# Two-layer hybrid network: Mamba scans, attention, FFNs and top-1 experts

A Trainium2 kernel in Tile, and a series of changes to it. Each change is traced through the code, then its result is given.

The kernel takes four batches of 512 tokens through a Mamba block, attention, a gated FFN, a ternary-weight FFN, a second Mamba block and a top-1 expert layer. Each batch is cut into Python generators such as `front0`, `scan0`, `first`, `dense`, `front1`, `scan1` and `second`, and `issue` interleaves them by due time, so that a scan of one batch is traced beside a front and an attention of others. TensorE writes PSUM through three `mm` slots, two `b_n` slots and one `y` slot; VectorE, ScalarE and GpSimd do the scans, norms, activations and products from PSUM and from SBUF tiles in the pools `const`, `tok`, `feat`, `scan` and `small`. Tile derives the data waits from tile accesses and slot reuse. A few `self.behind(...)` blocks add an issue-order edge behind an earlier instruction on the same engine.

## The inputs

The reference program's inputs, by name, type and shape:

~~~text
L0_attn_x: float32 [4, 512, 128]
L0_attn_norm_m_w: float32 [128]
L0_attn_in_proj_w: float32 [512, 128]
L0_attn_conv_w: float32 [256, 1, 4]
L0_attn_conv_b: float32 [256]
L0_attn_x_proj_w: float32 [33, 256]
L0_attn_dt_w: float32 [256, 1]
L0_attn_dt_b: float32 [256]
L0_attn_A_log: float32 [256, 16]
L0_attn_D_skip: float32 [256]
L0_attn_out_proj_w: float32 [128, 256]
L0_attn_norm_attn_w: float32 [128]
L0_attn_q_w: float32 [128, 128]
L0_attn_k_w: float32 [64, 128]
L0_attn_v_w: float32 [64, 128]
L0_attn_o_w: float32 [128, 128]
L0_attn_norm_ffn_w: float32 [128]
L0_attn_gate_w: float32 [341, 128]
L0_attn_up_w: float32 [341, 128]
L0_attn_down_w: float32 [128, 341]
L0_ffn_W_fc: float32 [512, 128]
L0_ffn_ln_w: float32 [512]
L0_ffn_ln_b: float32 [512]
L0_ffn_W_proj: float32 [128, 512]
L1_attn_W_in: float32 [128, 512]
L1_attn_conv_w: float32 [4, 1, 256]
L1_attn_conv_b: float32 [256]
L1_attn_W_x: float32 [256, 96]
L1_attn_W_dt: float32 [64, 256]
L1_attn_b_dt: float32 [256]
L1_attn_A_log: float32 [256, 16]
L1_attn_D: float32 [256]
L1_attn_W_out: float32 [256, 128]
L1_ffn_router_w: float32 [128, 8]
L1_ffn_router_b: float32 [8]
L1_ffn_w1: float32 [8, 128, 1024]
L1_ffn_w2: float32 [8, 512, 128]
~~~

## The kernel

This version passes the check below.

~~~python
from contextlib import ExitStack, nullcontext
import concourse.bass as bass
import concourse.tile as tile
from concourse import mybir
from concourse._compat import with_exitstack
from concourse.masks import make_causal_mask, make_identity
F32 = mybir.dt.float32
I32 = mybir.dt.int32
BF16 = mybir.dt.bfloat16
U32 = mybir.dt.uint32
AF = mybir.ActivationFunctionType
ALU = mybir.AluOpType
AX = mybir.AxisListType
PSUM = bass.MemoryType.PSUM
DRAM = bass.MemoryType.DRAM
P = 128
B, T, D = 4, 512, 128
NT = T // P
INNER, NB = 256, 2
NS, KC = 16, 4
DTR1 = 64
HEADS, HD = 4, 32
FFN = 341
FCH = [(0, 128), (128, 128), (256, 85)]
HID, NHC = 512, 4
E, EF = 8, 512
NX = NT + E - 1
WX = 2 * EF + (EF // P) * D
NG = 2
SCALE = HD ** -0.5
NEG = -1e30
_WIDTHS = [
    ("norm_m", 1), ("norm_a", 1), ("norm_f", 1),
    ("cb0", NB), ("db0", NB), ("al0", NB * NS), ("ds0", NB),
    ("lnw", NHC), ("lnb", NHC),
    ("cb1", NB), ("db1", NB), ("al1", NB * NS), ("ds1", NB),
]
COLS, _at = {}, 0
for _n, _w in _WIDTHS:
    COLS[_n] = (_at, _w)
    _at += _w
NV = _at
class Net:
    def __init__(self, ctx, tc, a, out):
        self.tc, self.nc, self.a, self.out = tc, tc.nc, a, out
        pool = lambda name, bufs, **k: ctx.enter_context(tc.tile_pool(name=name, bufs=bufs, **k))
        self.const = pool("const", 1)
        self.tok = pool("tok", 2)
        self.feat = pool("feat", 2)
        self.scan = pool("scan", 2)
        self.small = pool("small", 2)
        self.p_mm = pool("p_mm", 3, space=PSUM)
        self.p_b = pool("p_b", 2, space=PSUM)
        self.p_y = pool("p_y", 1, space=PSUM)
        self.dram = pool("dram", 2, space=DRAM)
        self.x = [None] * B
    def c(self, name, shape, dtype=F32):
        return self.const.tile(shape, dtype, tag=name, name=name)
    def t4(self, name, bufs=None):
        return self.tok.tile([P, NT, D], F32, tag=name, name=name, bufs=bufs)
    def ft(self, name, shape, bufs=None, tag=None):
        return self.feat.tile(shape, F32, tag=tag or name, name=name, bufs=bufs)
    def big(self, name, shape):
        return self.ft(name, shape, tag="big")
    def behind(self, ins):
        return nullcontext() if ins is None else self.tc.issue_after(ins.ins)
    def mm(self, name):
        return self.p_mm.tile([P, T], F32, tag="mm", name=name)
    def mm4(self, name):
        return self.p_mm.tile([P, NT, D], F32, tag="mm", name=name)
    def sm(self, name, shape, bufs=None):
        return self.small.tile(shape, F32, tag=name, name=name, bufs=bufs)
    def vec(self, name):
        at, w = COLS[name]
        return self.vecs[:, at:at + w]
    def load(self, name, shape, view=None):
        t = self.c(f"w_{name}", shape)
        self.nc.sync.dma_start(out=t, in_=self.a[name] if view is None else view)
        return t
    def rows(self, name, chunks):
        w = self.a[name].shape[1]
        return self.load(name, [P, chunks, w], self.a[name].rearrange("(c p) n -> p c n", p=P))
    def setup(self):
        nc = self.nc
        self.load_x(0)
        self.vecs = self.load("vecs", [P, NV])
        self.taps, self.wz, self.step, self.wbc, self.neg_a = [], [], [], [], []
        self.projections(0, "in_proj_t", 1)
        self.ident = self.c("ident", [P, P])
        make_identity(nc, self.ident)
        self.causal = self.c("causal", [P, P])
        make_causal_mask(nc, self.causal, mask_val=NEG)
        self.nhalf = self.c("nhalf", [P, NT])
        nc.gpsimd.memset(self.nhalf, -0.5)
        self.ones = self.c("ones", [P, P])
        nc.gpsimd.memset(self.ones, 1.0)
        self.index = self.c("index", [P, NT, E])
        nc.gpsimd.iota(
            self.index, pattern=[[0, NT], [1, E]], base=-E, channel_multiplier=0,
            allow_small_or_imprecise_dtypes=True,
        )
        for layer in range(2):
            na = self.c(f"nega{layer}", [P, NB * NS])
            nc.scalar.activation(na, self.vec(f"al{layer}"), AF.Exp)
            nc.vector.tensor_scalar(na, na, -1.0, None, ALU.mult)
            self.neg_a.append(na)
        pick = self.c("pick", [96, NS])
        nc.vector.tensor_tensor(pick, self.ident[:96, 0:NS], self.ident[:96, 32:32 + NS], ALU.add)
        nc.vector.tensor_tensor(pick, pick, self.ident[:96, 64:64 + NS], ALU.add)
        self.sel = self.c("sel", [96, NS, P], BF16)
        nc.vector.tensor_copy(self.sel, pick.unsqueeze(2).to_broadcast([96, NS, P]))
        self.xpad = []
        for k in range(2):
            t = self.c(f"xpad{k}", [P, KC - 1 + T])
            nc.gpsimd.memset(t[:, 0:KC - 1], 0.0)
            self.xpad.append(t)
        self.decay = []
        for k in range(3):
            t = self.c(f"decay{k}", [P, NG, T])
            nc.gpsimd.memset(t[:, :, 0:1], 0.0)
            self.decay.append(t)
        self.wout0 = self.rows("out_proj_t", NB)
        for b in range(1, B):
            self.load_x(b)
        self.wq = self.load("q_t", [D, D])
        self.wk = self.c("w_k_rep", [D, HEADS, HD])
        kt = self.a["k_t"]
        for h in range(HEADS):
            g = h // 2
            nc.sync.dma_start(out=self.wk[:, h, :], in_=kt[:, g * HD:(g + 1) * HD])
        self.wv = self.load("v_t", [D, 2 * HD])
        self.wo = self.load("o_t", [D, D])
        self.wg = self.load("gate_t", [D, FFN])
        self.wu = self.load("up_t", [D, FFN])
        self.wd = self.c("w_down", [P, len(FCH), D])
        for i, (f0, fn) in enumerate(FCH):
            nc.sync.dma_start(out=self.wd[:fn, i, :], in_=self.a["down_t"][f0:f0 + fn, :])
        raw = self.big("raw_fc", [D, HID])
        nc.sync.dma_start(out=raw, in_=self.a["fc_t"])
        self.wfc = self.ternary("fc", raw, [D, HID])
        raw = self.big("raw_pr", [P, NHC, D])
        nc.sync.dma_start(out=raw, in_=self.a["proj_t"].rearrange("(c p) n -> p c n", p=P))
        self.wpr = self.ternary("pr", raw, [P, NHC, D])
        self.projections(1, "win1", DTR1)
        self.wout1 = self.rows("wout1", NB)
        self.wr = self.load("router_w", [D, E])
        self.br = self.load("router_b", [P, E], self.a["router_b"].partition_broadcast(P))
        self.before = self.c("before", [P, P], BF16)
        nc.gpsimd.memset(self.before, 1.0)
        nc.gpsimd.affine_select(
            out=self.before, in_=self.before, pattern=[[1, P]], compare_op=ALU.is_gt,
            fill=0.0, base=0, channel_multiplier=-1,
        )
        self.ones_b = self.c("ones_b", [P, P], BF16)
        nc.gpsimd.memset(self.ones_b, 1.0)
        self.steps_k = self.c("steps_k", [P, E, NT])
        nc.gpsimd.iota(
            self.steps_k, pattern=[[0, E], [P, NT]], base=0, channel_multiplier=0,
            allow_small_or_imprecise_dtypes=True,
        )
        self.slot = self.c("slot", [P, NX, E])
        nc.gpsimd.iota(
            self.slot, pattern=[[1, NX], [0, E]], base=0, channel_multiplier=0,
            allow_small_or_imprecise_dtypes=True,
        )
        zero = self.big("zero", [P, NX, D])
        nc.gpsimd.memset(zero, 0.0)
        self.sorted = []
        for k in range(2):
            d = self.dram.tile([NX * P, D], F32, tag=f"sorted{k}", name=f"sorted{k}", bufs=1)
            nc.sync.dma_start(out=d.rearrange("(j p) d -> p j d", p=P), in_=zero)
            self.sorted.append(d)
    def projections(self, layer, win, dtr):
        nc = self.nc
        self.wz.append(self.load(f"z{layer}", [D, INNER], self.a[win][:, INNER:]))
        wx = self.ft("raw_in", [D, INNER], tag="pr", bufs=4)
        nc.sync.dma_start(out=wx, in_=self.a[win][:, :INNER])
        row = self.big("raw_cw", [P, KC, INNER])
        nc.sync.dma_start(
            out=row.rearrange("p k n -> p (k n)"), in_=self.a["cw_rows"][layer].partition_broadcast(P)
        )
        w = self.c(f"taps{layer}", [P, KC, INNER])
        nc.vector.tensor_tensor(w, row, wx.unsqueeze(1).to_broadcast([P, KC, INNER]), ALU.mult)
        self.taps.append(w)
        bc = self.ft("raw_bc", [P, NB, 2 * NS], tag="qT", bufs=1)
        nc.sync.dma_start(out=bc, in_=self.a[f"bc{layer}"].rearrange("(c p) n -> p c n", p=P))
        w = self.c(f"wbc{layer}", [P, NB, P])
        nc.gpsimd.memset(w, 0.0)
        for k in range(3):
            nc.gpsimd.tensor_copy(w[:, :, 32 * k:32 * k + NS], bc[:, :, 0:NS])
        nc.gpsimd.tensor_copy(w[:, :, 96:96 + NS], bc[:, :, NS:2 * NS])
        self.wbc.append(w)
        down = self.ft("raw_down", [DTR1, INNER], tag="pr", bufs=4)
        up = self.ft("raw_up", [DTR1, INNER], tag="pr", bufs=4)
        nc.sync.dma_start(out=down[:dtr], in_=self.a[f"down{layer}"])
        nc.sync.dma_start(out=up[:dtr], in_=self.a[f"up{layer}"])
        ps = self.mm("step_ps").rearrange("p (c n) -> p c n", c=NB)
        for c in range(NB):
            nc.tensor.matmul(
                ps[:, c, :], lhsT=down[:dtr, c * P:(c + 1) * P], rhs=up[:dtr], start=True, stop=True
            )
        w = self.c(f"step{layer}", [P, NB, INNER])
        nc.scalar.copy(w, ps)
        self.step.append(w)
    def ternary(self, name, raw, shape):
        nc = self.nc
        col = self.c(f"abs_{name}", [P, 1])
        nc.vector.tensor_reduce(
            col, raw, AX.X if len(shape) == 2 else AX.XY, ALU.add, apply_absolute_value=True
        )
        ps = self.mm(f"abs_ps_{name}")
        nc.tensor.matmul(ps[:, 0:1], lhsT=self.ones, rhs=col, start=True, stop=True)
        thr = self.c(f"thr_{name}", [P, 1])
        nc.vector.tensor_scalar(thr, ps[:, 0:1], 0.5 / (D * HID), 0.5e-6, ALU.mult, ALU.add)
        nthr = self.c(f"nthr_{name}", [P, 1])
        nc.vector.tensor_scalar(nthr, thr, -1.0, None, ALU.mult)
        low = self.big(f"low_{name}", shape)
        nc.vector.tensor_scalar(low, raw, nthr, None, ALU.is_lt)
        w = self.c(f"tern_{name}", shape)
        nc.vector.scalar_tensor_tensor(w, raw, thr, low, ALU.is_gt, ALU.subtract)
        return w
    def load_x(self, b):
        self.x[b] = self.tok.tile([P, NT, D], F32, tag="x", name=f"x_{b}", bufs=B)
        self.nc.sync.dma_start(out=self.x[b], in_=self.a["x"][b].rearrange("(t p) d -> p t d", p=P))
    def rstd(self, name, var, eps):
        nc = self.nc
        ve = self.sm("ve", [P, NT], bufs=4)
        nc.gpsimd.tensor_scalar(ve, var, eps, None, ALU.add)
        r = self.sm("r", [P, NT], bufs=4)
        nc.gpsimd.tensor_tensor(r, ve, self.nhalf, ALU.pow)
        return r
    def moments(self, name, parts):
        nc = self.nc
        mv = self.sm("mv", [P, NT, 2], bufs=4)
        for t, part in enumerate(parts):
            st = self.sm("st", [P, 6], bufs=4)
            nc.vector.bn_stats(st, part)
            nc.vector.bn_aggr(mv[:, t, :], st)
        return mv
    def layernorm(self, name, x):
        nc = self.nc
        mv = self.moments(name, [x[:, t, :] for t in range(NT)])
        r = self.rstd(name, mv[:, :, 1], 1e-5)
        y = self.t4("h", bufs=4) if name == "in" else self.t4("ln")
        for t in range(NT):
            nc.vector.tensor_scalar(
                y[:, t, :], x[:, t, :], mv[:, t, 0:1], r[:, t:t + 1], ALU.subtract, ALU.mult
            )
        return y
    def rmsnorm(self, name, x):
        nc = self.nc
        ss = self.sm("ss", [P, NT], bufs=4)
        y = self.t4("ln")
        for t in range(NT):
            nc.scalar.activation(y[:, t, :], x[:, t, :], AF.Square, scale=D ** -0.5, accum_out=ss[:, t:t + 1])
        r = self.rstd(name, ss, 1e-6)
        for t in range(NT):
            nc.vector.tensor_scalar(y[:, t, :], x[:, t, :], r[:, t:t + 1], None, ALU.mult)
        return y
    def transposed(self, x, scale=None, to=None):
        nc = self.nc
        ps = self.mm("tp")
        for t in range(NT):
            nc.tensor.transpose(ps[:, t * P:(t + 1) * P], x[:, t, :], self.ident)
        y = self.ft("xT", [P, T]) if to is None else to
        if scale is None:
            nc.scalar.copy(y, ps)
        else:
            nc.scalar.activation(y, ps, AF.Identity, scale=scale)
        return y
    def front(self, b, layer, x, scale=None):
        nc = self.nc
        cb, db = (self.vec(f"{n}{layer}") for n in ("cb", "db"))
        taps, wz, step = self.taps[layer], self.wz[layer], self.step[layer]
        xpad = self.xpad[self.fronts % 2]
        self.fronts += 1
        xT = self.transposed(x, scale, to=xpad[:, KC - 1:])
        yield
        xs = self.ft("xs", [P, NB, T])
        for c in range(NB):
            ps = self.mm("conv_ps")
            for k in range(KC):
                nc.tensor.matmul(
                    ps, lhsT=taps[:, k, c * P:(c + 1) * P], rhs=xpad[:, k:k + T],
                    start=(k == 0), stop=(k == KC - 1),
                )
            nc.scalar.activation(xs[:, c, :], ps, AF.Silu, bias=cb[:, c:c + 1])
            yield
        sz = self.ft("sz", [P, NB, T])
        for c in range(NB):
            ps = self.mm("z_ps")
            nc.tensor.matmul(
                ps, lhsT=wz[:, c * P:(c + 1) * P], rhs=xT, start=True, stop=True
            )
            nc.scalar.activation(sz[:, c, :], ps, AF.Silu)
        yield
        ps = self.mm("bc_ps")
        for c in range(NB):
            nc.tensor.matmul(
                ps, lhsT=self.wbc[layer][:, c, :], rhs=xs[:, c, :], start=(c == 0), stop=(c == NB - 1)
            )
        crow = self.ft("crow", [P, T], tag="f", bufs=5)
        nc.scalar.copy(crow[96:96 + NS, :], ps[96:96 + NS, :])
        cd = self.dram.tile([NS, T], F32, tag="cd", name="cd")
        nc.sync.dma_start(out=cd, in_=crow[96:96 + NS, :])
        parts = self.feat.tile([96, T], BF16, tag="parts", name="parts")
        rest = self.ft("rest", [96, T], tag="f", bufs=5)
        nc.scalar.copy(parts, ps[0:96, :])
        for lo, hi in ((32, 64), (64, 96)):
            nc.vector.tensor_tensor(rest[lo:hi, :], ps[lo:hi, :], parts[lo:hi, :], ALU.subtract)
            nc.vector.tensor_copy(parts[lo:hi, :], rest[lo:hi, :])
        nc.vector.tensor_tensor(parts[64:96, :], rest[64:96, :], parts[64:96, :], ALU.subtract)
        yield
        delta = self.ft("delta", [P, NB, T])
        du = self.ft("du", [P, NB, T])
        half = []
        for c in range(NB):
            v, e = self.ft("sp_v", [P, T], tag="f", bufs=5), self.ft("sp_e", [P, T], tag="f", bufs=5)
            ps = self.mm("dl_ps")
            for i in range(NB):
                nc.tensor.matmul(
                    ps, lhsT=step[:, i, c * P:(c + 1) * P], rhs=xs[:, i, :],
                    start=(i == 0), stop=(i == NB - 1),
                )
            nc.scalar.activation(v, ps, AF.Identity, bias=db[:, c:c + 1])
            nc.scalar.activation(e, ps, AF.Abs, bias=db[:, c:c + 1])
            half.append((v, e))
        yield
        for c, (v, e) in enumerate(half):
            nc.scalar.activation(e, e, AF.Exp, scale=-1.0)
        for c, (v, e) in enumerate(half):
            ln = self.ft("sp_l", [P, T], tag="f", bufs=5)
            nc.scalar.activation(ln, e, AF.Ln, bias=1.0)
            nc.vector.scalar_tensor_tensor(v, v, 0.0, e, ALU.max, ALU.add)
            nc.gpsimd.tensor_tensor(ln, ln, e, ALU.subtract)
            nc.vector.scalar_tensor_tensor(e, e, -0.5, e, ALU.mult, ALU.mult)
            nc.vector.scalar_tensor_tensor(ln, ln, 0.0, e, ALU.min, ALU.max)
            nc.gpsimd.tensor_tensor(delta[:, c, :], v, ln, ALU.add)
            nc.gpsimd.tensor_tensor(du[:, c, :], delta[:, c, :], xs[:, c, :], ALU.mult)
            yield
        self.m[b] = xs, sz, delta, du, parts, cd
    def scan_states(self, b, layer):
        nc = self.nc
        xs, sz, delta, du, parts, cd = self.m[b]
        ds, neg_a = self.vec(f"ds{layer}"), self.neg_a[layer]
        jobs = [(c, n) for c in range(NB) for n in range(0, NS, NG)]
        fed = {}
        def feed(k):
            c, n = jobs[k]
            b_n = self.p_b.tile([P, NG, T], F32, tag="b_n", name="b_n")
            for i in range(NG):
                nc.tensor.matmul(b_n[:, i, :], lhsT=self.sel[:, n + i, :], rhs=parts, start=True, stop=True)
            da = self.decay[k % 3]
            for i in range(NG):
                nc.scalar.activation(
                    da[:, i, 1:], delta[:, c, 1:], AF.Exp,
                    scale=neg_a[:, c * NS + n + i:c * NS + n + i + 1],
                )
            rep = self.scan.tile([P, NG, T], F32, tag="rep", name="rep", bufs=3)
            nc.sync.dma_start(
                out=rep.rearrange("p n t -> p (n t)"),
                in_=cd[n:n + NG, :].rearrange("n t -> (n t)").partition_broadcast(P),
            )
            fed[k] = b_n, da, rep
        def drain(k):
            c, n = jobs[k]
            if n == 0:
                y[c] = self.p_y.tile([P, T], F32, tag="y", name="y")
            hs = done[k]
            for i in range(NG):
                nc.tensor.matmul(
                    y[c], lhsT=self.ident, rhs=hs[:, i, :],
                    start=(n + i == 0), stop=(n + i == NS - 1),
                )
            if n + NG == NS:
                nc.vector.scalar_tensor_tensor(
                    xs[:, c, :], xs[:, c, :], ds[:, c:c + 1], y[c], ALU.mult, ALU.add
                )
        y, done = {}, {}
        feed(0)
        for k, (c, n) in enumerate(jobs):
            if k + 1 < len(jobs):
                feed(k + 1)
            b_n, da, rep = fed.pop(k)
            nc.vector.tensor_tensor(
                b_n, b_n, du[:, c, :].unsqueeze(1).to_broadcast([P, NG, T]), ALU.mult
            )
            hs = self.scan.tile([P, NG, T], F32, tag="hs", name="hs", bufs=4)
            nc.vector.tensor_tensor_scan(
                hs.rearrange("p n t -> p (n t)"), da.rearrange("p n t -> p (n t)"),
                b_n.rearrange("p n t -> p (n t)"), 0.0, ALU.mult, ALU.add,
            )
            nc.gpsimd.tensor_tensor(hs, hs, rep, ALU.mult)
            done[k] = hs
            if k >= 2:
                drain(k - 2)
            yield
        drain(len(jobs) - 2)
        drain(len(jobs) - 1)
    def back(self, b, layer):
        nc = self.nc
        xs, sz = self.m[b][:2]
        wout = self.wout0 if layer == 0 else self.wout1
        nc.gpsimd.tensor_tensor(xs, xs, sz, ALU.mult)
        po = self.mm4("out_ps")
        for t in range(NT):
            for c in range(NB):
                nc.tensor.matmul(
                    po[:, t, :], lhsT=xs[:, c, t * P:(t + 1) * P], rhs=wout[:, c, :],
                    start=(c == 0), stop=(c == NB - 1),
                )
        return po
    def front0(self, b):
        with self.behind(self.backs.get(self.fronts - 2)):
            self.h[b] = self.layernorm("in", self.x[b])
        x = self.rmsnorm("m", self.h[b])
        yield
        yield from self.front(b, 0, x, self.vec("norm_m"))
    def scan0(self, b):
        yield from self.scan_states(b, 0)
    def back0(self, b):
        h = self.h[b]
        self.backs[len(self.backs)] = self.nc.vector.tensor_tensor(h, h, self.back(b, 0), ALU.add)
    def attention(self, b):
        nc = self.nc
        h = self.h[b]
        with self.behind(self.last_head):
            x = self.rmsnorm("a", h)
        xT = self.transposed(x, self.vec("norm_a"))
        qT = self.ft("qT", [P, T], bufs=1)
        ps = self.mm("q_ps")
        nc.tensor.matmul(ps, lhsT=self.wq, rhs=xT, start=True, stop=True)
        nc.scalar.mul(qT, ps, SCALE)
        kT = self.ft("kT", [P, T], bufs=1)
        ps = self.mm("k_ps")
        nc.tensor.matmul(ps, lhsT=self.wk.rearrange("p h d -> p (h d)"), rhs=xT, start=True, stop=True)
        nc.scalar.copy(kT, ps)
        v = self.ft("v", [P, NT, 2 * HD], bufs=1)
        ps = self.mm4("v_ps")
        for t in range(NT):
            nc.tensor.matmul(
                ps[:, t, :2 * HD], lhsT=xT[:, t * P:(t + 1) * P], rhs=self.wv, start=True, stop=True
            )
        nc.scalar.copy(v, ps[:, :, :2 * HD])
        yield
        oT = qT
        turned = [None] * NT
        for hd in range(HEADS):
            hp = slice(hd * HD, (hd + 1) * HD)
            probs = []
            for i in range(NT):
                nk = (i + 1) * P
                ps = self.mm("s_ps")
                with self.behind(turned[i]):
                    nc.tensor.matmul(
                        ps[:, :nk], lhsT=qT[hp, i * P:nk], rhs=kT[hp, :nk], start=True, stop=True
                    )
                nc.vector.tensor_tensor(ps[:, i * P:nk], ps[:, i * P:nk], self.causal, ALU.add)
                nm = self.sm("nm", [P, 1], bufs=4)
                nc.vector.tensor_reduce(nm, ps[:, :nk], AX.X, ALU.max, negate=True)
                pr = self.ft("pr", [P, T], bufs=4)
                s = self.sm("s", [P, 1], bufs=4)
                nc.scalar.activation(pr[:, :nk], ps[:, :nk], AF.Exp, bias=nm, accum_out=s)
                rs = self.sm("rs", [P, 1], bufs=4)
                nc.vector.reciprocal(rs, s)
                nc.vector.tensor_scalar(pr[:, :nk], pr[:, :nk], rs, None, ALU.mult)
                probs.append(pr)
                yield
            po = self.mm("o_ps")
            for j in range(NT):
                w = (NT - j) * P
                tp = self.mm("tp")
                for i in range(j, NT):
                    turned[j] = nc.tensor.transpose(
                        tp[:, (i - j) * P:(i - j + 1) * P], probs[i][:, j * P:(j + 1) * P], self.ident
                    )
                pT = self.ft("pT", [P, T])
                nc.scalar.copy(pT[:, :w], tp[:, :w])
                g = hd // 2
                nc.tensor.matmul(
                    po[hp, j * P:], lhsT=v[:, j, g * HD:(g + 1) * HD], rhs=pT[:, :w],
                    start=(j == 0), stop=(j == NT - 1),
                )
                yield
            self.last_head = nc.scalar.copy(oT[hp, :], po[hp, :])
        ps = self.mm4("oproj_ps")
        for t in range(NT):
            nc.tensor.matmul(
                ps[:, t, :], lhsT=oT[:, t * P:(t + 1) * P], rhs=self.wo, start=True, stop=True
            )
        nc.vector.tensor_tensor(h, h, ps, ALU.add)
    def ffn(self, b):
        nc = self.nc
        h = self.h[b]
        xT = self.transposed(self.rmsnorm("f", h), self.vec("norm_f"))
        hT = self.big("hT", [P, len(FCH), T])
        for i, (f0, fn) in enumerate(FCH):
            pg = self.mm("gate_ps")
            nc.tensor.matmul(pg[:fn, :], lhsT=self.wg[:, f0:f0 + fn], rhs=xT, start=True, stop=True)
            pu = self.mm("up_ps")
            nc.tensor.matmul(pu[:fn, :], lhsT=self.wu[:, f0:f0 + fn], rhs=xT, start=True, stop=True)
            sg = self.ft("sg", [P, T], bufs=1)
            nc.scalar.activation(sg[:fn, :], pg[:fn, :], AF.Silu)
            nc.vector.tensor_tensor(hT[:fn, i, :], sg[:fn, :], pu[:fn, :], ALU.mult)
        yield
        ps = self.mm4("down_ps")
        for t in range(NT):
            for i, (f0, fn) in enumerate(FCH):
                nc.tensor.matmul(
                    ps[:, t, :], lhsT=hT[:fn, i, t * P:(t + 1) * P], rhs=self.wd[:fn, i, :],
                    start=(i == 0), stop=(i == len(FCH) - 1),
                )
        nc.vector.tensor_tensor(h, h, ps, ALU.add)
        nc.gpsimd.tensor_tensor(self.x[b], self.x[b], h, ALU.add)
        yield
    def bitffn(self, b):
        nc = self.nc
        xT = self.transposed(self.layernorm("b", self.x[b]))
        g = self.big("gelu", [P, NT, HID])
        for t in range(NT):
            ps = self.mm("fc_ps")
            nc.tensor.matmul(ps, lhsT=xT[:, t * P:(t + 1) * P], rhs=self.wfc, start=True, stop=True)
            nc.scalar.activation(g[:, t, :], ps, AF.Gelu)
        yield
        mv = self.moments("h", [g[:, t, :] for t in range(NT)])
        r = self.rstd("h", mv[:, :, 1], 1e-5)
        for t in range(NT):
            nc.vector.tensor_scalar(
                g[:, t, :], g[:, t, :], mv[:, t, 0:1], r[:, t:t + 1], ALU.subtract, ALU.mult
            )
        gT = self.big("geluT", [P, NHC, T])
        lw, lb = self.vec("lnw"), self.vec("lnb")
        for c in range(NHC):
            tp = self.mm("tp")
            for t in range(NT):
                nc.tensor.transpose(tp[:, t * P:(t + 1) * P], g[:, t, c * P:(c + 1) * P], self.ident)
            nc.scalar.activation(
                gT[:, c, :], tp, AF.Identity, scale=lw[:, c:c + 1], bias=lb[:, c:c + 1]
            )
            yield
        ps = self.mm4("proj_ps")
        for t in range(NT):
            for c in range(NHC):
                nc.tensor.matmul(
                    ps[:, t, :], lhsT=gT[:, c, t * P:(t + 1) * P], rhs=self.wpr[:, c, :],
                    start=(c == 0), stop=(c == NHC - 1),
                )
        nc.vector.tensor_tensor(self.x[b], self.x[b], ps, ALU.add)
    def front1(self, b):
        with self.behind(self.backs.get(self.fronts - 2)):
            x = self.layernorm("s", self.x[b])
        yield
        yield from self.front(b, 1, x)
    def scan1(self, b):
        yield from self.scan_states(b, 1)
    def back1(self, b):
        x = self.x[b]
        self.backs[len(self.backs)] = self.nc.vector.tensor_tensor(x, x, self.back(b, 1), ALU.add)
    def experts(self, b):
        nc = self.nc
        ln = self.layernorm("e", self.x[b])
        xT = self.transposed(ln)
        ps = self.mm4("router_ps")
        for t in range(NT):
            nc.tensor.matmul(
                ps[:, t, :E], lhsT=xT[:, t * P:(t + 1) * P], rhs=self.wr, start=True, stop=True
            )
        lg = self.sm("lg", [P, NT, E])
        nc.vector.tensor_tensor(lg, ps[:, :, :E], self.br.unsqueeze(1).to_broadcast([P, NT, E]), ALU.add)
        mx = self.sm("mx", [P, NT])
        nc.vector.tensor_reduce(mx, lg, AX.X, ALU.max)
        mxb = mx.unsqueeze(2).to_broadcast([P, NT, E])
        first = self.sm("first", [P, NT, E])
        nc.vector.tensor_tensor(first, lg, mxb, ALU.is_equal)
        nc.vector.tensor_tensor(first, first, self.index, ALU.mult)
        at = self.sm("at", [P, NT])
        nc.vector.tensor_reduce(at, first, AX.X, ALU.min)
        hot = self.sm("hot", [P, NT, E])
        nc.vector.tensor_tensor(hot, self.index, at.unsqueeze(2).to_broadcast([P, NT, E]), ALU.is_equal)
        nc.vector.tensor_tensor(lg, lg, mxb, ALU.subtract)
        nc.scalar.activation(lg, lg, AF.Exp)
        sum_e = self.sm("sum_e", [P, NT])
        nc.vector.tensor_reduce(sum_e, lg, AX.X, ALU.add)
        top = self.sm("top", [P, NT])
        nc.vector.reciprocal(top, sum_e)
        hb = self.small.tile([P, NT, E], BF16, tag="hot_b", name="hot_b")
        nc.vector.tensor_copy(hb, hot)
        rk = self.mm("rank_ps")[:, :NT * E].rearrange("p (t e) -> p t e", e=E)
        nc.tensor.matmul(rk, lhsT=self.before, rhs=hb, start=True, stop=False)
        for s in range(1, NT):
            nc.tensor.matmul(
                rk[:, s:, :], lhsT=self.ones_b, rhs=hb[:, :NT - s, :], start=False, stop=(s == NT - 1)
            )
        ct = self.mm("count_ps")[:, :E]
        for t in range(NT):
            nc.tensor.matmul(ct, lhsT=self.ones_b, rhs=hb[:, t, :], start=(t == 0), stop=(t == NT - 1))
        over = self.sm("over", [P, E, NT])
        nc.vector.tensor_tensor(over, ct.unsqueeze(2).to_broadcast([P, E, NT]), self.steps_k, ALU.is_gt)
        tiles = self.sm("tiles", [P, E])
        nc.vector.tensor_reduce(tiles, over, AX.X, ALU.add)
        end = self.sm("end", [P, E])
        nc.vector.tensor_tensor_scan(end, self.ones[:, :E], tiles, 0.0, ALU.mult, ALU.add)
        base = self.sm("base", [P, E])
        nc.vector.tensor_tensor(base, end, tiles, ALU.subtract)
        nc.vector.tensor_scalar(base, base, float(P), None, ALU.mult)
        at = self.sm("slot_of", [P, NT, E])
        nc.vector.tensor_tensor(at, base.unsqueeze(1).to_broadcast([P, NT, E]), rk, ALU.add)
        nc.vector.tensor_tensor(at, at, hot, ALU.mult)
        pos = self.sm("pos", [P, NT])
        nc.vector.tensor_reduce(pos, at, AX.X, ALU.add)
        posi = self.small.tile([P, NT], I32, tag="pos_i", name="pos_i")
        nc.vector.tensor_copy(posi, pos)
        past = self.sm("past", [P, NX, E])
        nc.vector.tensor_tensor(past, end.unsqueeze(1).to_broadcast([P, NX, E]), self.slot, ALU.is_le)
        own = self.sm("own", [P, NX])
        nc.vector.tensor_reduce(own, past, AX.X, ALU.add)
        nc.vector.tensor_scalar(own, own, float(E - 1), None, ALU.min)
        owni = self.small.tile([P, NX], I32, tag="own_i", name="own_i")
        nc.vector.tensor_copy(owni, own)
        srt = self.sorted[b % 2]
        for t in range(NT):
            nc.gpsimd.indirect_dma_start(
                out=srt, out_offset=bass.IndirectOffsetOnAxis(ap=posi[:, t:t + 1].bitcast(U32), axis=0),
                in_=ln[:, t, :], in_offset=None,
            )
        yield
        back = self.dram.tile([NX * P, D], F32, tag="back", name="back")
        def load(j):
            xg = self.ft("xg", [P, D], bufs=2)
            nc.sync.dma_start(out=xg, in_=srt[j * P:(j + 1) * P, :])
            e = nc.sync.value_load(owni[0:1, j:j + 1], min_val=0, max_val=E - 1)
            w = self.ft("w_x", [P, WX], bufs=2)
            nc.sync.dma_start(out=w, in_=self.a["wx_rows"][bass.ds(e, 1)].rearrange("o p n -> (o p) n"))
            tp = self.mm("tp")
            nc.tensor.transpose(tp[:, :P], xg, self.ident)
            xj = self.ft("xj", [P, P])
            nc.scalar.copy(xj, tp[:, :P])
            return w, xj
        def down(j, w, sa):
            ps = self.mm("w2_ps")
            for f in range(EF // P):
                nc.tensor.matmul(
                    ps[:, :D], lhsT=sa[:, f, :], rhs=w[:, 2 * EF + f * D:2 * EF + (f + 1) * D],
                    start=(f == 0), stop=(f == EF // P - 1),
                )
            yj = self.ft("yj", [P, D])
            nc.scalar.copy(yj, ps[:, :D])
            nc.sync.dma_start(out=back[j * P:(j + 1) * P, :], in_=yj)
        ahead, last = load(0), None
        for j in range(NX):
            w, xj = ahead
            pa = self.mm4("a_ps")
            for f in range(EF // P):
                nc.tensor.matmul(
                    pa[:, f, :], lhsT=w[:, f * P:(f + 1) * P], rhs=xj, start=True, stop=True
                )
            sa = self.ft("sa", [P, EF // P, P], bufs=2)
            nc.scalar.activation(sa, pa, AF.Silu)
            pg = self.mm4("g_ps")
            for f in range(EF // P):
                nc.tensor.matmul(
                    pg[:, f, :], lhsT=w[:, EF + f * P:EF + (f + 1) * P], rhs=xj, start=True, stop=True
                )
            nc.vector.tensor_tensor(sa, sa, pg, ALU.mult)
            if last is not None:
                down(j - 1, *last)
            last = w, sa
            if j + 1 < NX:
                ahead = load(j + 1)
            yield
        down(NX - 1, *last)
        acc = self.t4("acc", bufs=1)
        for t in range(NT):
            nc.gpsimd.indirect_dma_start(
                out=acc[:, t, :], out_offset=None, in_=back,
                in_offset=bass.IndirectOffsetOnAxis(ap=posi[:, t:t + 1].bitcast(U32), axis=0),
            )
        nc.gpsimd.tensor_tensor(acc, acc, top.unsqueeze(2).to_broadcast([P, NT, D]), ALU.mult)
        nc.gpsimd.tensor_tensor(acc, acc, self.x[b], ALU.add)
        self.store(b, acc)
    def store(self, b, t):
        self.nc.sync.dma_start(out=self.out[b].rearrange("(t p) d -> p t d", p=P), in_=t)
    def first(self, b):
        self.back0(b)
        yield from self.attention(b)
    def dense(self, b):
        yield from self.ffn(b)
        yield from self.bitffn(b)
    def second(self, b):
        self.back1(b)
        yield from self.experts(b)
    def run(self):
        self.h, self.m = [None] * B, [None] * B
        self.fronts, self.backs, self.last_head = 0, {}, None
        self.setup()
        for _ in self.front0(0):
            pass
        stages = []
        for b in range(B):
            stages += [(b, 1.0, self.scan0(b)), (B + b, 1.0, self.scan1(b))]
            if b > 0:
                stages.append((b - 1, 0.95, self.front0(b)))
            stages.append((b + 1, 0.95, self.first(b)))
            stages.append((b + 2, 0.95, self.dense(b)))
            stages.append((b + 3, 0.95, self.front1(b)))
            stages.append((b + B + 1, 1.0, self.second(b)))
        issue(stages)
def steps(g):
    return {
        "scan0": 17, "scan1": 17, "front0": 9, "front1": 9, "first": 34, "dense": 8, "second": 13,
    }[g.__name__]
def issue(stages):
    due = [[at, long / steps(g), g] for at, long, g in stages]
    while due:
        s = min(due, key=lambda s: s[0])
        s[0] += s[1]
        if next(s[2], s) is s:
            due.remove(s)
@with_exitstack
def tile_net(ctx: ExitStack, tc: tile.TileContext, a, out):
    Net(ctx, tc, a, out).run()
def _layout(i):
    import numpy as np
    g = {k: np.asarray(v) for k, v in i.items()}
    l0, f0, l1, f1 = "L0_attn_", "L0_ffn_", "L1_attn_", "L1_ffn_"
    def col(v):
        v = v.reshape(-1, P, *v.shape[1:])
        return np.swapaxes(v, 0, 1).reshape(P, -1)
    vecs = {
        "norm_m": col(g[l0 + "norm_m_w"]), "norm_a": col(g[l0 + "norm_attn_w"]),
        "norm_f": col(g[l0 + "norm_ffn_w"]),
        "cb0": col(g[l0 + "conv_b"]), "db0": col(g[l0 + "dt_b"]), "al0": col(g[l0 + "A_log"]),
        "ds0": col(g[l0 + "D_skip"]), "lnw": col(g[f0 + "ln_w"]), "lnb": col(g[f0 + "ln_b"]),
        "cb1": col(g[l1 + "conv_b"]),
        "db1": col(g[l1 + "b_dt"]), "al1": col(g[l1 + "A_log"]), "ds1": col(g[l1 + "D"]),
    }
    a = {
        "x": g[l0 + "x"],
        "vecs": np.concatenate([vecs[n] for n, _ in _WIDTHS], axis=1),
        "in_proj_t": g[l0 + "in_proj_w"].T, "bc0": g[l0 + "x_proj_w"][:2 * NS].T,
        "down0": g[l0 + "x_proj_w"][2 * NS:], "up0": g[l0 + "dt_w"].T, "out_proj_t": g[l0 + "out_proj_w"].T,
        "q_t": g[l0 + "q_w"].T, "k_t": g[l0 + "k_w"].T, "v_t": g[l0 + "v_w"].T,
        "o_t": g[l0 + "o_w"].T, "gate_t": g[l0 + "gate_w"].T, "up_t": g[l0 + "up_w"].T,
        "down_t": g[l0 + "down_w"].T, "fc_t": g[f0 + "W_fc"].T, "proj_t": g[f0 + "W_proj"].T,
        "win1": g[l1 + "W_in"], "bc1": g[l1 + "W_x"][:, DTR1:],
        "down1": g[l1 + "W_x"][:, :DTR1].T, "up1": g[l1 + "W_dt"],
        "wout1": g[l1 + "W_out"], "router_w": g[f1 + "router_w"], "router_b": g[f1 + "router_b"],
        "cw_rows": np.stack([g[l0 + "conv_w"][:, 0, :].T.reshape(-1), g[l1 + "conv_w"].reshape(-1)]),
        "wx_rows": np.concatenate(
            [g[f1 + "w1"], g[f1 + "w2"].reshape(E, EF // P, P, D).swapaxes(1, 2).reshape(E, P, -1)], axis=2
        ),
    }
    return {k: np.ascontiguousarray(v) for k, v in a.items()}
def kernel(**inputs):
    import concourse.bacc as bacc
    from concourse.bass_utils import run_bass_kernel_spmd
    nc = bacc.Bacc("TRN2", target_bir_lowering=False, num_devices=1)
    arrays = {f"in_{k}": v for k, v in _layout(inputs).items()}
    a = {
        k[3:]: nc.dram_tensor(k, v.shape, mybir.dt.from_np(v.dtype), kind="ExternalInput").ap()
        for k, v in arrays.items()
    }
    out = nc.dram_tensor("out", (B, T, D), F32, kind="ExternalOutput").ap()
    with tile.TileContext(nc) as tc:
        tile_net(tc, a, out)
    r = run_bass_kernel_spmd(nc, [arrays], core_ids=[0])
    return r.results[0]["out"]
~~~

## The check

Each version is built for the chip and then run in the instruction-level simulator with its race detector on. The run must end, and the outputs must be finite and agree with the reference within bounds. A version can fail by a data race (a PSUM bank conflict among them), a semaphore race, a deadlock, NaN or inf, wrong values, a read of memory that it has not written, or a refusal by the build. The simulator fills memory that was never written with NaN and refuses most reads of bytes that still belong to an earlier tile. Tile gives a tile its slot at its first write; tiles of one tag take their slots in the order in which the code first writes them, while other ready work may be reordered; a deadlock over slots is found when the kernel is built.

## Change 1, to the kernel above

~~~diff
--- before.py
+++ after.py
@@ -499,7 +499,7 @@
             nc.tensor.matmul(pg[:fn, :], lhsT=self.wg[:, f0:f0 + fn], rhs=xT, start=True, stop=True)
             pu = self.mm("up_ps")
             nc.tensor.matmul(pu[:fn, :], lhsT=self.wu[:, f0:f0 + fn], rhs=xT, start=True, stop=True)
-            sg = self.ft("sg", [P, T], bufs=1)
+            sg = self.ft("sg", [P, T], tag="sa", bufs=3)
             nc.scalar.activation(sg[:fn, :], pg[:fn, :], AF.Silu)
             nc.vector.tensor_tensor(hT[:fn, i, :], sg[:fn, :], pu[:fn, :], ALU.mult)
         yield
@@ -547,8 +547,7 @@
                 )
         nc.vector.tensor_tensor(self.x[b], self.x[b], ps, ALU.add)
     def front1(self, b):
-        with self.behind(self.backs.get(self.fronts - 2)):
-            x = self.layernorm("s", self.x[b])
+        x = self.layernorm("s", self.x[b])
         yield
         yield from self.front(b, 1, x)
     def scan1(self, b):
~~~

The change moves `sg` in `ffn` to tag `sa` with `bufs=3` and drops the ordering of `front1`'s layernorm behind `self.backs`. Two things are to be checked: whether tag `sa`, requested with `bufs=3` in `ffn` and `bufs=2` in `experts`, serves interleaved `sg` and `sa` tiles without a circular wait, and whether `layernorm("s")` without that edge leaves the earlier back able to proceed.

`dense(0)` is due at 2 and `second(0)` at 5, so `issue` traces `ffn(0)` before any line of `experts`. There `self.ft("sg", [P, T], tag="sa", bufs=3)` opens tag `sa` of pool `feat` with three slots. In the second step of `second(0)`, at `j = 0`, `sa = self.ft("sa", [P, EF // P, P], bufs=2)` reaches the same pool, and `tag or name` again gives `sa`. Both tiles are 2,048 bytes per partition, so only the count differs.

Tiles of one tag share one set of slots. The other shared tags repeat one count everywhere: each `f` tile states 5 and each `pr` tile 4. Here one set is declared with 3 and then with 2, and the request in `experts` is rejected during tracing, before scheduling hands out any slot.

`back` requests only `out_ps` of tag `mm`, while `layernorm("s")` takes `ln`, `mv`, `st`, `ve` and `r`. Without the edge the norm withholds nothing the back asks for, so that place holds; the build stops at `sa` in `experts`.

Verdict: the build refuses it.

Result: the version was refused by the build.

~~~text
AssertionError: In a pool, same tags must have the same bufs, align_bytes and offset, but bufs 2 != 3 or align_bytes 32 != 32 or offset None != None for sa
  line 716, in issue: if next(s[2], s) is s:
  line 690, in second: yield from self.experts(b)
  line 656, in experts: sa = self.ft("sa", [P, EF // P, P], bufs=2)
  line 62, in ft: return self.feat.tile(shape, F32, tag=tag or name, name=name, bufs=bufs)
~~~

## Change 2, to the kernel above

~~~diff
--- before.py
+++ after.py
@@ -444,17 +444,15 @@
         nc.scalar.copy(v, ps[:, :, :2 * HD])
         yield
         oT = qT
-        turned = [None] * NT
         for hd in range(HEADS):
             hp = slice(hd * HD, (hd + 1) * HD)
             probs = []
             for i in range(NT):
                 nk = (i + 1) * P
                 ps = self.mm("s_ps")
-                with self.behind(turned[i]):
-                    nc.tensor.matmul(
-                        ps[:, :nk], lhsT=qT[hp, i * P:nk], rhs=kT[hp, :nk], start=True, stop=True
-                    )
+                nc.tensor.matmul(
+                    ps[:, :nk], lhsT=qT[hp, i * P:nk], rhs=kT[hp, :nk], start=True, stop=True
+                )
                 nc.vector.tensor_tensor(ps[:, i * P:nk], ps[:, i * P:nk], self.causal, ALU.add)
                 nm = self.sm("nm", [P, 1], bufs=4)
                 nc.vector.tensor_reduce(nm, ps[:, :nk], AX.X, ALU.max, negate=True)
@@ -471,7 +469,7 @@
                 w = (NT - j) * P
                 tp = self.mm("tp")
                 for i in range(j, NT):
-                    turned[j] = nc.tensor.transpose(
+                    nc.tensor.transpose(
                         tp[:, (i - j) * P:(i - j + 1) * P], probs[i][:, j * P:(j + 1) * P], self.ident
                     )
                 pT = self.ft("pT", [P, T])
~~~

The change removes `turned`, so the score matmuls no longer carry an ordering edge behind the previous head's transposes. Two things are to be checked: whether a next-head `s_ps` can hold an `mm` slot without blocking the transposes that release its `pr` slot, and whether every score matmul reads its rows of `qT` before the head's copy overwrites them through `oT`.

`s_ps`, `tp` and `o_ps` share the 3 slots of `mm`; `pr` has 4. Score `i` of the next head empties into the `pr` slot that this head's `probs[i]` holds until the transposes of `j = 0` to `i` have read it. The code first writes this head's four `s_ps`, then `tp` 0, `o_ps`, `tp` 1, 2 and 3, and only then the next head's `s_ps`. Tiles of one tag are first written in that order, so when the next `s_ps` gets a slot, all four `tp` tiles already have theirs. Their transposes need no further `mm` slot, so they run, `pr` is released, and the waiting `s_ps` drains.

`qT[hp, i * P:nk]` reads only the 32 partitions of its head, and `nc.scalar.copy(oT[hp, :], po[hp, :])` writes the same 32. `tp` 0 transposes all four `probs`, each made by `AF.Exp` from its `s_ps`, and `po` accumulates from the resulting `pT`. The copy therefore depends on all four scores of its head, while other heads read other partitions.

Verdict: it passes the check.

Result: the version passed the check.

## Change 3, on top of change 2

~~~diff
--- before.py
+++ after.py
@@ -443,7 +443,7 @@
             )
         nc.scalar.copy(v, ps[:, :, :2 * HD])
         yield
-        oT = qT
+        oT = self.ft("oT", [P, T], bufs=1)
         for hd in range(HEADS):
             hp = slice(hd * HD, (hd + 1) * HD)
             probs = []
~~~

The change gives the attention output `oT` its own single-slot tile instead of writing it over `qT`. Two things are to be checked: whether the additional `[P, T]` tile in `feat` fits in SBUF beside all other pools, and whether the single slots of `qT` and `oT`, now released at different points, can pass from one batch's attention to the next without a circular wait.

A `[P, T]` float32 tile is 2,048 bytes per partition, and tag `oT` is new, so it shares no slot. In the version it starts from, the tags of `feat` come to 104,448 bytes: `big` 16,384, `w_x` 12,288, `f` 10,240, five tags of 8,192, and 24,576 in the rest. The new total is 106,496. `const` takes 52,768, `tok` 11 × 2,048 = 22,528 and `scan` 7 × 4,096 = 28,672, which makes 210,464.

The Trainium skill's page "SBUF — State Buffer" leaves 208 KiB of each 224 KiB partition after the descriptor scratch, 212,992 bytes. At most 2,528 remain. `small`, the last SBUF pool opened, needs 3,968: eight four-slot tags take 1,024 and the two-slot tags of `experts` 2,944. It does not fit.

The 34 steps of `first(b)` all fall before b + 2, when the next attention begins, so its `mm` tiles stand behind this one's `oproj_ps`. `qT` passes on after the scores and `oT` after the output projection, without a circle. The refusal is one of space alone.

Verdict: the build refuses it.

Result: the version was refused by the build.

~~~text
ValueError: Not enough space for pool "small" with 3.875 kb per partition, max_allocated=0 in MemoryType.SB. There was 2.3125 kb per partition left
  Pool allocated at kernel.py:46
  line 763, in kernel: tile_net(tc, a, out)
~~~

## Change 4, to the kernel above

~~~diff
--- before.py
+++ after.py
@@ -272,8 +272,8 @@
         nc = self.nc
         cb, db = (self.vec(f"{n}{layer}") for n in ("cb", "db"))
         taps, wz, step = self.taps[layer], self.wz[layer], self.step[layer]
+        self.fronts += 1
         xpad = self.xpad[self.fronts % 2]
-        self.fronts += 1
         xT = self.transposed(x, scale, to=xpad[:, KC - 1:])
         yield
         xs = self.ft("xs", [P, NB, T])
@@ -411,8 +411,7 @@
                 )
         return po
     def front0(self, b):
-        with self.behind(self.backs.get(self.fronts - 2)):
-            self.h[b] = self.layernorm("in", self.x[b])
+        self.h[b] = self.layernorm("in", self.x[b])
         x = self.rmsnorm("m", self.h[b])
         yield
         yield from self.front(b, 0, x, self.vec("norm_m"))
@@ -420,13 +419,11 @@
         yield from self.scan_states(b, 0)
     def back0(self, b):
         h = self.h[b]
-        self.backs[len(self.backs)] = self.nc.vector.tensor_tensor(h, h, self.back(b, 0), ALU.add)
+        self.nc.vector.tensor_tensor(h, h, self.back(b, 0), ALU.add)
     def attention(self, b):
         nc = self.nc
         h = self.h[b]
-        with self.behind(self.last_head):
-            x = self.rmsnorm("a", h)
-        xT = self.transposed(x, self.vec("norm_a"))
+        xT = self.transposed(self.rmsnorm("a", h), self.vec("norm_a"))
         qT = self.ft("qT", [P, T], bufs=1)
         ps = self.mm("q_ps")
         nc.tensor.matmul(ps, lhsT=self.wq, rhs=xT, start=True, stop=True)
~~~

The change increments `self.fronts` before choosing `xpad`, removes the ordering edges in `front0` and `attention`, and stops `back0` recording in `self.backs`. Two things are to be checked: whether the norms in `front0` and `front1` can take their slots without blocking the back that releases `xs`, and whether `rmsnorm("a")` without its `self.last_head` edge leaves the previous attention able to finish.

`self.backs` now receives only `back1` adds. `front1` asks for keys 2 to 5 when at most keys 0 and 1 exist, so every front norm runs without an edge. `back` requests one new tile, `out_ps` of tag `mm`; the norms take `h`, `ln`, `mv`, `st`, `ss`, `ve` and `r`, and `h` has 4 slots for 4 batches. A front's norm holds one of 2 `ln` slots until its `tp`; the other serves `rmsnorm("f")` and `rmsnorm("a")`, whose transposes follow in the same step. That `tp` is in the front's second step, while the back is in the first step of `first` or `second`. So `out_ps` comes earlier in `mm` order, and `xs` is released. Both `xpad` tiles have zeroed leading columns and still alternate.

`back0(b)` is traced after all 34 steps of `first(b - 1)`, so its `out_ps` is first written after the previous `oproj_ps`. The first matmul into `oproj_ps` reads all partitions of `oT`, hence follows all four head copies. `rmsnorm("a", h)` reads the `h` made from `out_ps`, so data and the `mm` order together put it behind the last head.

Verdict: it passes the check.

Result: the version passed the check.

## Change 5, to the kernel above

~~~diff
--- before.py
+++ after.py
@@ -489,9 +489,6 @@
                 ps[:, t, :], lhsT=oT[:, t * P:(t + 1) * P], rhs=self.wo, start=True, stop=True
             )
         nc.vector.tensor_tensor(h, h, ps, ALU.add)
-    def ffn(self, b):
-        nc = self.nc
-        h = self.h[b]
         xT = self.transposed(self.rmsnorm("f", h), self.vec("norm_f"))
         hT = self.big("hT", [P, len(FCH), T])
         for i, (f0, fn) in enumerate(FCH):
@@ -499,7 +496,7 @@
             nc.tensor.matmul(pg[:fn, :], lhsT=self.wg[:, f0:f0 + fn], rhs=xT, start=True, stop=True)
             pu = self.mm("up_ps")
             nc.tensor.matmul(pu[:fn, :], lhsT=self.wu[:, f0:f0 + fn], rhs=xT, start=True, stop=True)
-            sg = self.ft("sg", [P, T], bufs=1)
+            sg = self.ft("sg", [P, T])
             nc.scalar.activation(sg[:fn, :], pg[:fn, :], AF.Silu)
             nc.vector.tensor_tensor(hT[:fn, i, :], sg[:fn, :], pu[:fn, :], ALU.mult)
         yield
@@ -680,12 +677,12 @@
         self.store(b, acc)
     def store(self, b, t):
         self.nc.sync.dma_start(out=self.out[b].rearrange("(t p) d -> p t d", p=P), in_=t)
+    def dense(self, b):
+        yield from self.attention(b)
+        yield from self.bitffn(b)
     def first(self, b):
         self.back0(b)
-        yield from self.attention(b)
-    def dense(self, b):
-        yield from self.ffn(b)
-        yield from self.bitffn(b)
+        yield from self.dense(b)
     def second(self, b):
         self.back1(b)
         yield from self.experts(b)
@@ -700,14 +697,13 @@
             stages += [(b, 1.0, self.scan0(b)), (B + b, 1.0, self.scan1(b))]
             if b > 0:
                 stages.append((b - 1, 0.95, self.front0(b)))
-            stages.append((b + 1, 0.95, self.first(b)))
-            stages.append((b + 2, 0.95, self.dense(b)))
+            stages.append((b + 1, 1.95, self.first(b)))
             stages.append((b + 3, 0.95, self.front1(b)))
             stages.append((b + B + 1, 1.0, self.second(b)))
         issue(stages)
 def steps(g):
     return {
-        "scan0": 17, "scan1": 17, "front0": 9, "front1": 9, "first": 34, "dense": 8, "second": 13,
+        "scan0": 17, "scan1": 17, "front0": 9, "front1": 9, "first": 39, "second": 13,
     }[g.__name__]
 def issue(stages):
     due = [[at, long / steps(g), g] for at, long, g in stages]
~~~

The change folds `ffn` into `attention`, runs it with `bitffn` as one stage of length 1.95 over 39 steps, and gives `sg` two slots. Two things are to be checked: whether `bitffn`'s final add to `self.x[b]` is traced before `front1(b)` reads it, and whether consecutive batches' attentions can share single-slot `qT`, `kT` and `v` without holding `mm` slots the earlier one needs.

`attention` now has 35 yields and `bitffn` 5, so step 41 makes the last add to `self.x[b]`, 40 × 0.05 after b + 1. The floating-point sum ends just under b + 3, where `front1(b)` starts, so the add is traced first.

`first(b + 1)` starts at b + 2, while batch b is in head 2. Its `q_ps`, `k_ps` and `v_ps` take all 3 `mm` slots and can empty only into `qT`, `kT` and `v`. Batch b holds those through its later heads, whose `mm` tiles stand behind the three. That circle is a fault, but slots are scheduled on leaving the TileContext, after `tile_net` has closed its pools.

Space fails earlier. `self.ft("sg", [P, T])` takes the pool's default of 2 slots, 2,048 bytes more, so `feat` is 106,496. With `const` 52,768, `tok` 22,528 and `scan` 28,672 the sum is 210,464. The Trainium skill's page "SBUF — State Buffer" gives 208 KiB, 212,992 bytes; at most 2,528 remain, and `small`, opened last, needs 3,968.

Verdict: the build refuses it.

Result: the version was refused by the build.

~~~text
ValueError: Not enough space for pool "small" with 3.875 kb per partition, max_allocated=0 in MemoryType.SB. There was 2.3125 kb per partition left
  Pool allocated at kernel.py:46
  line 761, in kernel: tile_net(tc, a, out)
~~~

## Change 6, to the kernel above

~~~diff
--- before.py
+++ after.py
@@ -554,8 +554,7 @@
     def scan1(self, b):
         yield from self.scan_states(b, 1)
     def back1(self, b):
-        x = self.x[b]
-        self.backs[len(self.backs)] = self.nc.vector.tensor_tensor(x, x, self.back(b, 1), ALU.add)
+        self.nc.vector.tensor_tensor(self.x[b], self.x[b], self.back(b, 1), ALU.add)
     def experts(self, b):
         nc = self.nc
         ln = self.layernorm("e", self.x[b])
@@ -626,7 +625,7 @@
         yield
         back = self.dram.tile([NX * P, D], F32, tag="back", name="back")
         def load(j):
-            xg = self.ft("xg", [P, D], bufs=2)
+            xg = self.ft("xg", [P, D], bufs=3)
             nc.sync.dma_start(out=xg, in_=srt[j * P:(j + 1) * P, :])
             e = nc.sync.value_load(owni[0:1, j:j + 1], min_val=0, max_val=E - 1)
             w = self.ft("w_x", [P, WX], bufs=2)
@@ -654,7 +653,7 @@
                 nc.tensor.matmul(
                     pa[:, f, :], lhsT=w[:, f * P:(f + 1) * P], rhs=xj, start=True, stop=True
                 )
-            sa = self.ft("sa", [P, EF // P, P], bufs=2)
+            sa = self.ft("sa", [P, EF // P, P], bufs=3)
             nc.scalar.activation(sa, pa, AF.Silu)
             pg = self.mm4("g_ps")
             for f in range(EF // P):
~~~

The change stops `back1` recording its add in `self.backs` and raises `xg` and `sa` in `experts` to three slots. Two things are to be checked: whether each front's layernorm remains safely ordered when `self.backs.get(self.fronts - 2)` searches only `back0` entries, and whether the additional `xg` and `sa` slots fit in SBUF beside all other pools.

`front0(2)` and `front0(3)` look up keys 0 and 1, which are `back0(0)` and `back0(1)`. `front1(0)` and `front1(1)` look up 2 and 3 before `first(2)` and `first(3)` are traced, and get none. `front1(2)` and `front1(3)` look up 4 and 5, which four `back0` entries never fill. For these two, `second(0)` and `second(1)` are traced first. There `layernorm("e")` writes `st` after the `back1` add it reads, and `layernorm("s")` writes tag `st` later in the same order. The norm stays behind the back.

One more `xg` slot is 512 bytes per partition and one more `sa` slot 2,048, so `feat` grows from 104,448 to 107,008. `const` takes 52,768, `tok` 11 × 2,048 = 22,528 and `scan` 7 × 4,096 = 28,672, together 210,976.

The Trainium skill's page "SBUF — State Buffer" leaves 208 KiB per partition after the descriptor scratch, 212,992 bytes, so at most 2,016 remain. `small` is the last SBUF pool opened, and its tags need 1,024 + 2,944 = 3,968 bytes. It cannot be placed.

Verdict: the build refuses it.

Result: the version was refused by the build.

~~~text
ValueError: Not enough space for pool "small" with 3.875 kb per partition, max_allocated=0 in MemoryType.SB. There was 1.8125 kb per partition left
  Pool allocated at kernel.py:46
  line 764, in kernel: tile_net(tc, a, out)
~~~
